# Whole kernel in raw Bass: eight-step graph Euler integration folded into a Horner polynomial, layernorm, masked four-head attention and a second layernorm, pipelined over five engines with hand-counted semaphores

A Trainium2 kernel in raw Bass, reviewed for correctness before it was run.

## The reference

~~~python
import numpy as np
import jax
import jax.numpy as jnp
def _softmax(x, axis=-1):
    return jax.nn.softmax(x, axis=axis)
def _gelu(x):
    return jax.nn.gelu(x, approximate=True)
def _silu(x):
    return jax.nn.silu(x)
def _sigmoid(x):
    return jax.nn.sigmoid(x)
def _layernorm(x, axis=-1, eps=1e-05):
    m = jnp.mean(x, axis=axis, keepdims=True)
    v = jnp.var(x, axis=axis, keepdims=True)
    return (x - m) / jnp.sqrt(v + eps)
def _scatter_add(tgt, idx, src, axis=0):
    return tgt.at[idx].add(src)
def _segment_sum(src, seg, n):
    return jax.ops.segment_sum(src, seg, n)
kernel_name = 'mk_adj_resnorm_d2_adj_r2_3a7ebd'
def setup_inputs(seed: int=0):
    np.random.seed(seed)
    _w = jnp.asarray
    def _rec_inputs():
        import jax
        import jax.numpy as jnp
        _gk = jax.random.key(seed)
        x = 7.22e-05 + 1 * jax.random.normal(jax.random.fold_in(_gk, 1), (16, 512, 128), jnp.float32)
        _a = jax.random.bernoulli(jax.random.fold_in(_gk, 2), 0.03125, (512, 512))
        _a = jnp.logical_or(_a, jnp.swapaxes(_a, -1, -2))
        _a = jnp.logical_or(_a, jnp.eye(512, dtype=bool))
        _af = _a.astype(jnp.float32)
        _af = _af * jax.random.uniform(jax.random.fold_in(_gk, 3), (512, 512), jnp.float32, 0.05, 0.000976562)
        adj = _af
        return (x, adj)
    x, adj = _rec_inputs()
    def _L0_gnn_setup():
        import jax, jax.numpy as jnp
        import numpy as np
        N_STEPS = 8
        SPATIAL_SCALE = 1.0
        key = jax.random.key(seed)
        ks = jax.random.split(key, 6)
        B, N, D = (32, 512, 128)
        x = jax.random.normal(ks[0], (B, N, D), dtype=jnp.float32)
        adj_mx = jax.random.uniform(ks[1], (N, N), dtype=jnp.float32) / N
        alpha_train = jnp.ones((N,), dtype=jnp.float32)
        w = jnp.eye(D, dtype=jnp.float32) + 0.01 * jax.random.normal(ks[2], (D, D), dtype=jnp.float32)
        d = jax.random.uniform(ks[3], (D,), dtype=jnp.float32)
        fc_in_w = jax.random.normal(ks[4], (D, D), dtype=jnp.float32) * (1.0 / np.sqrt(D))
        fc_in_b = jnp.zeros((D,), dtype=jnp.float32)
        return {'x': x, 'adj_mx': adj_mx, 'alpha_train': alpha_train, 'w': w, 'd': d, 'fc_in_w': fc_in_w, 'fc_in_b': fc_in_b, 'vt': 0}
    _L0_gnn_all = _L0_gnn_setup()
    _L0_gnn_in = {k: v for k, v in _L0_gnn_all.items() if k in ('alpha_train', 'w', 'd', 'fc_in_w', 'fc_in_b')}
    del _L0_gnn_all
    def _L1_gnn_setup():
        import jax, jax.numpy as jnp
        import numpy as np
        B, N, IN_DIM, OUT_DIM, H = (2, 2048, 128, 128, 4)
        HEAD_DIM = OUT_DIM // H
        EDGE_P = 0.01
        key = jax.random.key(seed)
        k1, k2, k3 = jax.random.split(key, 3)
        h = jax.random.normal(k1, (B, N, IN_DIM), dtype=jnp.float32)
        W = jax.random.normal(k2, (IN_DIM, 3 * OUT_DIM), dtype=jnp.float32) / np.sqrt(IN_DIM)
        adj = (jax.random.uniform(k3, (N, N)) < EDGE_P).astype(jnp.float32)
        adj = jnp.maximum(adj, jnp.eye(N, dtype=jnp.float32))
        return {'h': h, 'W': W, 'adj': adj}
    _L1_gnn_all = _L1_gnn_setup()
    _L1_gnn_in = {k: v for k, v in _L1_gnn_all.items() if k in ('W',)}
    del _L1_gnn_all
    return {'x': x, 'adj': adj, 'L0_gnn_alpha_train': _L0_gnn_in['alpha_train'], 'L0_gnn_w': _L0_gnn_in['w'], 'L0_gnn_d': _L0_gnn_in['d'], 'L0_gnn_fc_in_w': _L0_gnn_in['fc_in_w'], 'L0_gnn_fc_in_b': _L0_gnn_in['fc_in_b'], 'L1_gnn_W': _L1_gnn_in['W']}
def reference(x, adj, L0_gnn_alpha_train, L0_gnn_w, L0_gnn_d, L0_gnn_fc_in_w, L0_gnn_fc_in_b, L1_gnn_W):
    import jax
    import jax.numpy as jnp
    def _L0_gnn_ref(x, adj_mx, alpha_train, w, d, fc_in_w, fc_in_b, vt):
        import jax, jax.numpy as jnp
        import numpy as np
        N_STEPS = 8
        SPATIAL_SCALE = 1.0
        x0 = jax.lax.stop_gradient(x)
        h = jnp.einsum('bnd,ed->bne', x, fc_in_w) + fc_in_b
        alph = jax.nn.sigmoid(alpha_train)[:, None]
        d_clamped = jnp.clip(d, 0.0, 1.0)
        w_eff = w * d_clamped @ w.T
        dt = jnp.float32(SPATIAL_SCALE / N_STEPS)
        def euler_step(h, _):
            ax = jnp.einsum('nm,bmd->bnd', adj_mx, h)
            f = alph * 0.5 * (ax - h) + h @ w_eff - h + x0
            return (h + dt * f, None)
        h, _ = jax.lax.scan(euler_step, h, None, length=N_STEPS)
        return h
    def _L1_gnn_ref(h, W, adj):
        import jax, jax.numpy as jnp
        import numpy as np
        B, N, IN_DIM, OUT_DIM, H = (2, 2048, 128, 128, 4)
        HEAD_DIM = OUT_DIM // H
        EDGE_P = 0.01
        Bn, Nn, _ = h.shape
        qkv = h @ W
        qkv = qkv.reshape(Bn, Nn, 3, H, HEAD_DIM).transpose(2, 0, 3, 1, 4)
        q, k, v = (qkv[0], qkv[1], qkv[2])
        mask = jnp.where(adj == 0, -jnp.inf, 0.0)
        scores = jnp.einsum('bhid,bhjd->bhij', q, k) / np.sqrt(HEAD_DIM) + mask
        attn = jax.nn.softmax(scores, axis=-1)
        out = jnp.einsum('bhij,bhjd->bhid', attn, v)
        return out.transpose(0, 2, 1, 3).reshape(Bn, Nn, OUT_DIM)
    x = _layernorm(x + _L0_gnn_ref(x, adj, L0_gnn_alpha_train, L0_gnn_w, L0_gnn_d, L0_gnn_fc_in_w, L0_gnn_fc_in_b, 0), axis=-1)
    x = _layernorm(x + _L1_gnn_ref(x, L1_gnn_W, adj), axis=-1)
    return x
_drawn_inputs = setup_inputs
def setup_inputs(seed=0):
    import zlib
    import numpy as np
    out = dict(_drawn_inputs(seed))
    spreads = {'L0_gnn_alpha_train': (1.0, 0.2), 'L0_gnn_fc_in_b': (0.0, 0.1)}
    factors = {}
    for name, (base, spread) in spreads.items():
        noise = np.random.default_rng([zlib.crc32(name.encode()), seed]).standard_normal(out[name].shape)
        drawn = base * np.exp(spread * noise) if base else spread * noise
        out[name] = jnp.asarray(drawn.astype(out[name].dtype))
    for name, factor in factors.items():
        out[name] = (out[name] * factor).astype(out[name].dtype)
    return out
~~~

## The kernel

A first version; none has passed the check yet.

The eight linear Euler steps become a polynomial in the scaled adjacency, with feature-side coefficients `R_0..R_8` and bias rows built once in a preamble. Four batches at a time then run a Horner recurrence on the tensor engine, using float32r high/low splits to stay near fp32. Layernorm, QKV, masked softmax attention and the second layernorm of earlier batches are interleaved with that recurrence through one shared `EVENTS` order. Every cross-engine edge is a counting semaphore, and in the loops most targets are expressions of the loop registers.

~~~python
from contextlib import ExitStack
import concourse.bass as bass
from concourse import mybir
F32 = mybir.dt.float32
F32R = mybir.dt.float32r
ALU = mybir.AluOpType
ACT = mybir.ActivationFunctionType
B, N, D = 16, 512, 128
P = 128
NT = N // P
GB = 4
NG = B // GB
STEPS = 8
DT = 1.0 / STEPS
H = 4
HD = D // H
SCALE = HD ** -0.5
EPS = 1e-5
NEG = -1e30
SLOT = D + 2
RS = STEPS + 1
VW = 2 * HD + 2
KS = 3 * HD
IPG = STEPS // 2
TPI = 2 * NT
PREP = IPG
ATT = IPG + 1
UPG = 2 * NT + IPG * TPI
EVENTS = [
    ("TR", 0, 0), ("TR", 0, 1), ("S", 1, 0), ("S", 1, 1), ("LN1", 0, 0), ("L0", 0, 0),
    ("TR", 0, 2), ("TR", 0, 3), ("S", 1, 2), ("S", 1, 3), ("X1T", 0, 0), ("L0", 1, 0),
    ("PV", 0, 0), ("TR", 1, 0), ("TR", 1, 1), ("S", 2, 0), ("S", 2, 1), ("Q", 0, 0), ("L0", 2, 0),
    ("K", 0, 0), ("TR", 1, 2), ("TR", 1, 3), ("S", 2, 2), ("S", 2, 3), ("CB", 0, 0), ("L0", 3, 0),
    ("PV", 1, 0), ("TR", 2, 0), ("TR", 2, 1), ("S", 3, 0), ("S", 3, 1), ("L0", 4, 0),
    ("TR", 2, 2), ("TR", 2, 3), ("S", 3, 2), ("S", 3, 3), ("CB", 1, 0), ("L0", 5, 0),
    ("PV", 2, 0), ("TR", 3, 0), ("TR", 3, 1), ("S0", 0, 0), ("S0", 0, 1), ("L0", 6, 0),
    ("TR", 3, 2), ("TR", 3, 3), ("S0", 0, 2), ("S0", 0, 3), ("CB", 2, 0), ("L0", 7, 0),
    ("PV", 3, 0), ("V", 0, 0), ("CB", 3, 0), ("LN2", 0, 0),
]
PREP_KINDS = ("LN1", "X1T", "Q", "K", "V", "S0")
ATT_KINDS = ("TR", "S", "PV", "CB", "LN2")
M_KINDS = ("X1T", "Q", "K", "V", "CB")
def events(horner, prep, att):
    m = 0
    for kind, a, b in EVENTS:
        if kind == "L0" and not horner or kind in PREP_KINDS and not prep or kind in ATT_KINDS and not att:
            continue
        yield kind, a, b, m
        m += kind in M_KINDS
M_FULL = sum(k in M_KINDS for k, _, _ in EVENTS)
M_PREP = sum(k in M_KINDS and k in PREP_KINDS for k, _, _ in EVENTS)
def m_base(it, first):
    return 0 if first else M_PREP + M_FULL * (it - ATT)
def carry_waits(eng, passed):
    eng.sem_inc(passed, 1)
def run_iterations(eng, boundary, iteration, unroll=False):
    boundary(0)
    with eng.Fori(0, IPG) as j:
        iteration(0, j, True, False, False)
    boundary(1)
    iteration(1, 0, True, True, False)
    with eng.Fori(1, IPG) as j:
        iteration(1, j, True, True, True)
    def middle(g):
        boundary(g)
        with eng.Fori(0, IPG) as j:
            iteration(g, j, True, True, True)
    if unroll:
        for g in range(2, NG):
            middle(g)
    else:
        with eng.Fori(2, NG) as g:
            middle(g)
    boundary(NG)
    with eng.Fori(0, IPG) as j:
        iteration(NG, j, False, True, True)
    iteration(NG + 1, 0, False, False, True)
def gnn_kernel(nc, x, adj, alpha, w, d, fc_w, fc_b, w_qkv, out):
    with ExitStack() as ctx:
        def sb(name, shape, dt=F32):
            return ctx.enter_context(nc.sbuf_tensor(name, shape, dt))
        def sem(name):
            return ctx.enter_context(nc.semaphore(name))
        ident = sb("ident", [P, P])
        decay_ident = sb("decay_ident", [P, P])
        ones = sb("ones", [P, P], F32R)
        fold = sb("fold", [P, HD + 2])
        pick = sb("pick", [P, RS])
        mask = sb("mask", [P, NT, N])
        PTh = sb("PTh", [P, NT, N], F32R)
        PTl = sb("PTl", [P, NT, N], F32R)
        Rh = sb("Rh", [P, RS, D], F32R)
        Rl = sb("Rl", [P, RS, D], F32R)
        rb = sb("rb", [P, RS, D], F32R)
        Wh = sb("Wh", [P, 3 * D], F32R)
        Wl = sb("Wl", [P, 3 * D], F32R)
        w_sb = sb("w_sb", [P, D])
        wT = sb("wT", [P, D])
        wdT = sb("wdT", [P, D])
        Qm = sb("Qm", [P, D])
        W_sb = sb("W_sb", [P, 3 * D])
        dcol = sb("dcol", [P, 1])
        dclip = sb("dclip", [P, 1])
        alph = sb("alph", [P, NT])
        rate = sb("rate", [P, NT])
        nrate = sb("nrate", [P, NT])
        bcols = sb("bcols", [P, 64])
        brow = sb("brow", [P, D], F32R)
        xin = sb("xin", [P, GB, NT, D])
        xTh = sb("xTh", [P, GB, N], F32R)
        xTl = sb("xTl", [P, GB, N], F32R)
        Yh = sb("Yh", [P, 2, NT, N], F32R)
        Yl = sb("Yl", [P, 2, NT, N], F32R)
        u = sb("u", [P, NT, N])
        x1 = sb("x1", [P, NT, D])
        x1res = sb("x1res", [P, NT, D])
        x1Th = sb("x1Th", [P, N], F32R)
        x1Tl = sb("x1Tl", [P, N], F32R)
        qh = sb("qh", [P, N], F32R)
        ql = sb("ql", [P, N], F32R)
        kh = sb("kh", [P, N], F32R)
        kl = sb("kl", [P, N], F32R)
        Qs = sb("Qs", [P, H, N], F32R)
        Ks = sb("Ks", [P, H, N], F32R)
        V = sb("V", [P, NT * H, VW], F32R)
        Sm = sb("Sm", [P, 2, N])
        negmax = sb("negmax", [P, H * NT])
        E = sb("E", [P, 2, NT, N])
        ETh = sb("ETh", [P, NT, N], F32R)
        ETl = sb("ETl", [P, NT, N], F32R)
        oT = sb("oT", [P, 2, N])
        rec = sb("rec", [P, NT])
        att = sb("att", [P, NT, D])
        y = sb("y", [P, NT, D])
        stats = sb("stats", [P, 2, NT, 6])
        mv = sb("mv", [P, 2, NT, 2])
        var = sb("var", [P, 2, NT])
        rstd = sb("rstd", [P, 2, NT])
        minus_half = sb("minus_half", [P, NT])
        Rst = sb("Rst", [P, 2, RS + 1, SLOT])
        Padj = E[:, 0, :, :]
        def bank(name):
            return ctx.enter_context(nc.psum_tensor(name, [P, N], F32))
        psL = [bank("psL0"), bank("psL1")]
        psS = [bank("psS0"), bank("psS1")]
        psE = [bank("psE0"), bank("psE1")]
        psO = bank("psO")
        psM = bank("psM")
        R_BANKS = [psL[0], psL[1], psO]
        in_w = sem("in_w")
        in_adj = sem("in_adj")
        in_fc = sem("in_fc")
        in_qkv = sem("in_qkv")
        c_ident = sem("c_ident")
        c_pool = sem("c_pool")
        dve_passed = sem("dve_passed")
        pool_passed = sem("pool_passed")
        c_pow = sem("c_pow")
        c_vec = sem("c_vec")
        c_act = sem("c_act")
        c_pe = sem("c_pe")
        xin_in = sem("xin_in")
        l0_mm = sem("l0_mm")
        l0_hi = sem("l0_hi")
        l0_lo = sem("l0_lo")
        u_sum = sem("u_sum")
        x1_done = sem("x1_done")
        x1_kept = sem("x1_kept")
        m_mm = sem("m_mm")
        m_hi = sem("m_hi")
        m_ev = sem("m_ev")
        stacked = [sem(f"stacked{h}") for h in range(H)]
        s_mm = sem("s_mm")
        s_max = sem("s_max")
        s_exp = sem("s_exp")
        t_mm = sem("t_mm")
        t_hi = sem("t_hi")
        t_lo = sem("t_lo")
        o_mm = sem("o_mm")
        o_ev = sem("o_ev")
        r_done = sem("r_done")
        z_done = sem("z_done")
        y_done = sem("y_done")
        y_out = sem("y_out")
        ln = [sem("ln1"), sem("ln2")]
        root = [sem("root1"), sem("root2")]
        T_FREE = 2
        def f(ap):
            return ap.bitcast(F32)
        def unit0(it, g):
            return TPI * it + 2 * NT * (g + 1)
        def s_unit(a, h, i):
            return (a * H + h) * NT + i
        x_v = x.rearrange("b (t p) d -> p b t d", p=P)
        out_v = out.rearrange("b (t p) d -> p b t d", p=P)
        block = ctx.enter_context(nc.Block())
        @block.sync
        def _(sp):
            sp.dma_start(w_sb[:, :], w).then_inc(in_w, 16)
            sp.dma_start(dcol[:, :], d.rearrange("(p a) -> p a", a=1)).then_inc(in_w, 16)
            sp.dma_start(Rst[:, 0, 1, 0:D], fc_w).then_inc(in_fc, 16)
            sp.dma_start(Rst[:, 0, 1, D:D + 1], fc_b.rearrange("(p a) -> p a", a=1)).then_inc(in_fc, 16)
            sp.dma_start(Padj, adj.rearrange("(t p) m -> p t m", p=P)).then_inc(in_adj, 16)
            sp.dma_start(alph[:, :], alpha.rearrange("(t p) -> p t", p=P),
                         allow_slow_non_contiguous=True).then_inc(in_adj, 16)
            sp.dma_start(W_sb[:, :], w_qkv).then_inc(in_qkv, 16)
            sp.dma_start(xin[:, :, :, :], x_v[:, 0:GB]).then_inc(xin_in, 16)
            def boundary(g):
                if isinstance(g, int) and g >= NG - 1:
                    return
                sp.wait_ge(l0_mm, UPG * g + GB)
                sp.dma_start(xin[:, :, :, :], x_v[:, bass.ds((g + 1) * GB, GB)]).then_inc(xin_in, 16)
            def iteration(g, j, horner, prep, attend):
                it = g * IPG + j
                if prep:
                    first = not attend
                    k_at = next(m for kind, _, _, m in events(horner, prep, attend) if kind == "K")
                    sp.wait_ge(m_ev, m_base(it, first) + k_at + 1)
                    for h in range(H):
                        if attend:
                            sp.wait_ge(s_mm, s_unit(it - ATT, h, NT))
                        rows = slice(h * HD, (h + 1) * HD)
                        for r, (q, k) in enumerate(((qh, kh), (ql, kh), (qh, kl))):
                            at = slice(r * HD, (r + 1) * HD)
                            sp.dma_start(f(Qs[at, h, :]), f(q[rows, :])).then_inc(stacked[h], 16)
                            sp.dma_start(f(Ks[at, h, :]), f(k[rows, :])).then_inc(stacked[h], 16)
                if attend:
                    sp.wait_ge(y_done, it - ATT + 1)
                    sp.dma_start(out_v[:, bass.ds(it - ATT, 1)],
                                 y[:, :, :].rearrange("p (o t) d -> p o t d", o=1)).then_inc(y_out, 16)
            run_iterations(sp, boundary, iteration, unroll=True)
            sp.wait_ge(y_out, 16 * B)
        @block.gpsimd
        def _(pool):
            nc.gpsimd.memset(ident[:, :], 0.0).then_inc(c_ident, 1)
            pool.wait_ge(c_ident, 1)
            nc.gpsimd.affine_select(out=ident[:, :], in_=ident[:, :], compare_op=ALU.not_equal, fill=1.0,
                                    base=0, pattern=[[-1, P]], channel_multiplier=1).then_inc(c_ident, 1)
            nc.gpsimd.memset(Rst[:, 1, 1:RS + 1, :], 0.0).then_inc(c_pool, 1)
            nc.gpsimd.memset(Rst[:, 0, 2:RS + 1, :], 0.0)
            nc.gpsimd.memset(Rst[:, 0, 1, D + 1:SLOT], 0.0).then_inc(c_pool, 1)
            nc.gpsimd.memset(Rst[:, :, 0, :], 0.0).then_inc(c_pool, 1)
            nc.gpsimd.memset(pick[:, :], 0.0).then_inc(c_pool, 1)
            nc.gpsimd.memset(bcols[:, :], 0.0).then_inc(c_pool, 1)
            nc.gpsimd.memset(f(rb[:, :, :]), 0.0).then_inc(c_pool, 1)
            nc.gpsimd.memset(f(ones[:, :]), 1.0).then_inc(c_pool, 1)
            nc.gpsimd.memset(f(V[:, :, 2 * HD:VW]), 1.0).then_inc(c_pool, 1)
            nc.gpsimd.memset(fold[:, :], 0.0).then_inc(c_pool, 1)
            nc.gpsimd.memset(minus_half[:, :], -0.5).then_inc(c_pow, 1)
            pool.wait_ge(c_pow, 1)
            pool.wait_ge(c_pool, 9)
            for half in range(2):
                nc.gpsimd.affine_select(out=pick[:, :], in_=pick[:, :], compare_op=ALU.not_equal, fill=1.0,
                                        base=-(RS - 1) - 32 * half, pattern=[[1, RS]],
                                        channel_multiplier=1).then_inc(c_pool, 1)
                pool.wait_ge(c_pool, 10 + half)
            for half in range(3):
                cols = slice(HD, HD + 1) if half == 2 else slice(0, HD)
                nc.gpsimd.affine_select(out=fold[:, cols], in_=fold[:, cols], compare_op=ALU.not_equal,
                                        fill=1.0, base=-HD * half, pattern=[[-1, cols.stop - cols.start]],
                                        channel_multiplier=1).then_inc(c_pool, 1)
                pool.wait_ge(c_pool, 12 + half)
            def boundary(g):
                if isinstance(g, int) and g == 0:
                    return
                for t in range(NT):
                    pool.wait_ge(l0_lo, UPG * g - NT + t + 1)
                    if t == 0:
                        pool.wait_ge(x1_done, (g - 1) * GB)
                    nc.gpsimd.tensor_tensor(u[:, t, :], f(Yh[:, 0, t, :]), f(Yl[:, 0, t, :]),
                                            ALU.add).then_inc(u_sum, 1)
            def inverse_root(which, count):
                pool.wait_ge(ln[which], 3 * count + 3)
                nc.gpsimd.tensor_tensor(rstd[:, which, :], var[:, which, :], minus_half[:, :],
                                        ALU.pow).then_inc(root[which], 1)
            def iteration(g, j, horner, prep, attend):
                it = g * IPG + j
                if prep:
                    batch = it - PREP
                    inverse_root(0, batch)
                    pool.wait_ge(x1_done, batch + 1)
                    pool.wait_ge(z_done, batch)
                    carry_waits(pool, pool_passed)
                    nc.gpsimd.tensor_copy(x1res[:, :, :], x1[:, :, :]).then_inc(x1_kept, 1)
                if attend:
                    inverse_root(1, it - ATT)
            run_iterations(pool, boundary, iteration)
        @block.scalar
        def _(act):
            act.wait_ge(in_adj, 32)
            nc.scalar.activation(rate[:, :], alph[:, :], ACT.Tanh, scale=0.5).then_inc(c_act, 1)
            act.wait_ge(in_qkv, 16)
            nc.scalar.activation(Wh[:, :], W_sb[:, :], ACT.Copy).then_inc(c_act, 1)
            for m in range(NT):
                act.wait_ge(c_pe, 2 + STEPS + 1 + m)
                nc.scalar.activation(PTh[:, m, :], (psS + psE)[m][:, :], ACT.Copy).then_inc(c_act, 1)
            for c in range(3):
                q0, q1 = 4 * c, min(4 * c + 4, RS)
                act.wait_ge(c_pe, 2 + STEPS + NT + 2 + c)
                nc.scalar.activation(Rh[:, q0:q1, :], R_BANKS[c][:, 0:(q1 - q0) * D].rearrange(
                    "p (q d) -> p q d", d=D), ACT.Copy).then_inc(c_act, 1)
            def high(bank_ap, dst):
                return nc.scalar.activation(dst, bank_ap, ACT.Copy)
            def boundary(g):
                if isinstance(g, int) and g == NG:
                    return
                for n in range(GB):
                    act.wait_ge(l0_mm, UPG * g + n + 1)
                    high(psL[n % 2][:, :], xTh[:, n, :]).then_inc(l0_hi, 1)
                for t in range(NT):
                    act.wait_ge(l0_mm, UPG * g + GB + t + 1)
                    if not isinstance(g, int) or g > 0:
                        act.wait_ge(u_sum, (g - 1) * NT + t + 1)
                    high(psL[t % 2][:, :], Yh[:, 0, t, :]).then_inc(l0_hi, 1)
            def exponential(a, h, i, fresh):
                s = s_unit(a, h, i)
                act.wait_ge(s_max, s + 1)
                if not fresh:
                    act.wait_ge(t_mm, s_unit(a, h - 1, 0))
                nc.scalar.activation(E[:, h % 2, i, :], Sm[:, i % 2, :], ACT.Exp, scale=-1.0,
                                     bias=negmax[:, h * NT + i:h * NT + i + 1]).then_inc(s_exp, 1)
            def iteration(g, j, horner, prep, attend):
                it = g * IPG + j
                a, p = it - ATT, it - PREP
                hi = 0
                for kind, n, i, m in events(horner, prep, attend):
                    if kind == "L0":
                        act.wait_ge(l0_mm, unit0(it, g) + n + 1)
                        high(psL[n % 2][:, :], Yh[:, 1 - n // NT, n % NT, :]).then_inc(l0_hi, 1)
                    elif kind in ("X1T", "Q", "K", "V"):
                        act.wait_ge(m_mm, m_base(it, not attend) + m + 1)
                        if kind == "X1T":
                            dst, src = x1Th[:, :], psM[:, :]
                        elif kind == "V":
                            dst, src = V[:, :, 0:HD], psM[:, :].rearrange("p (a d) -> p a d", d=HD)
                        else:
                            dst, src = (qh if kind == "Q" else kh)[:, :], psM[:, :]
                            if kind == "Q":
                                for h in range(H):
                                    act.wait_ge(stacked[h], 6 * 16 * p)
                        high(src, dst).then_inc(m_hi, 1)
                    elif kind == "S":
                        exponential(a, n, i, False)
                    elif kind == "S0":
                        exponential(p, 0, i, not attend)
                    elif kind == "TR":
                        act.wait_ge(t_mm, s_unit(a, n, i) + 1)
                        high(psE[i % 2][:, :], ETh[:, i, :]).then_inc(t_hi, 1)
                    elif kind == "PV":
                        act.wait_ge(o_mm, a * H + n + 1)
                        nc.scalar.activation(oT[0:2 * HD + 1, n % 2, :], psO[0:2 * HD + 1, :],
                                             ACT.Copy).then_inc(o_ev, 1)
            run_iterations(act, boundary, iteration)
        @block.tensor
        def _(pe):
            mm = nc.tensor.matmul
            pe.wait_ge(c_ident, 2)
            pe.wait_ge(in_w, 32)
            nc.tensor.transpose(psM[:, 0:D], w_sb[:, :], ident[:, :]).then_inc(c_pe, 1)
            pe.wait_ge(c_vec, 3)
            mm(psM[:, 0:D], wdT[:, :], wT[:, :], start=True, stop=True).then_inc(c_pe, 1)
            pe.wait_ge(in_fc, 32)
            pe.wait_ge(c_pool, 3)
            for t in range(STEPS):
                pe.wait_ge(c_vec, 5 + t)
                for c in range(t // 3 + 1):
                    k0, k1 = 3 * c, min(3 * c + 3, t + 1)
                    last = mm(R_BANKS[c][:, 0:(k1 - k0) * SLOT], Qm[:, :],
                              Rst[:, t % 2, 1 + k0:1 + k1, :], start=True, stop=True)
                last.then_inc(c_pe, 1)
            pe.wait_ge(c_vec, 5 + STEPS + 1)
            for m in range(NT):
                for t in range(NT):
                    last = nc.tensor.transpose((psS + psE)[m][:, t * P:(t + 1) * P],
                                               Padj[:, t, m * P:(m + 1) * P], ident[:, :])
                last.then_inc(c_pe, 1)
            pe.wait_ge(c_vec, 5 + STEPS + 2)
            mm(psM[0:64, 0:D], bcols[:, :], ident[:, :], start=True, stop=True).then_inc(c_pe, 1)
            for c in range(3):
                for q in range(4 * c, min(4 * c + 4, RS)):
                    last = nc.tensor.transpose(R_BANKS[c][:, (q - 4 * c) * D:(q - 4 * c + 1) * D],
                                               Rst[:, STEPS % 2, RS - q, 0:D], ident[:, :])
                last.then_inc(c_pe, 1)
            pe.wait_ge(c_vec, 5 + STEPS + 10)
            def coefficient(bank_ap, q, t, alone):
                mm(bank_ap, ones[:, :], bcast_mid(rb[:, q, :]), start=True, stop=False)
                for b in range(GB):
                    cols = bank_ap[:, b * D:(b + 1) * D]
                    nodes = slice(t * P, (t + 1) * P)
                    mm(cols, xTh[:, b, nodes], Rh[:, q, :], start=False, stop=False)
                    mm(cols, xTh[:, b, nodes], Rl[:, q, :], start=False, stop=False)
                    last = mm(cols, xTl[:, b, nodes], Rh[:, q, :], start=False,
                              stop=alone and b == GB - 1)
                return last
            def bcast_mid(ap):
                return bass.AP(ap.tensor, ap.offset, [list(ap.ap[0]), [0, GB], list(ap.ap[-1])])
            def boundary(g):
                if isinstance(g, int) and g == NG:
                    return
                fresh = isinstance(g, int) and g == 0
                pe.wait_ge(xin_in, 16 * (g + 1))
                for b in range(GB):
                    if not fresh or b >= 2:
                        pe.wait_ge(l0_lo, UPG * g + b - 1)
                    for t in range(NT):
                        last = nc.tensor.transpose(psL[b % 2][:, t * P:(t + 1) * P],
                                                   xin[:, b, t, :], ident[:, :])
                    last.then_inc(l0_mm, 1)
                for t in range(NT):
                    pe.wait_ge(l0_lo, UPG * g + GB + t - (t > 0))
                    coefficient(psL[t % 2][:, :], slice(0, 1), t, True).then_inc(l0_mm, 1)
            def horner_tile(g, j, n):
                step, t = n // NT, n % NT
                unit = unit0(g * IPG + j, g) + n
                pe.wait_ge(l0_lo, unit - 1)
                coefficient(psL[n % 2][:, :], bass.ds(2 * j + 1 + step, 1), t, False)
                for k in range(NT):
                    if t == 0 and k == NT - 1:
                        pe.wait_ge(l0_lo, unit)
                    nodes = slice(t * P, (t + 1) * P)
                    mm(psL[n % 2][:, :], PTh[:, k, nodes], Yh[:, step, k, :], start=False, stop=False)
                    mm(psL[n % 2][:, :], PTh[:, k, nodes], Yl[:, step, k, :], start=False, stop=False)
                    last = mm(psL[n % 2][:, :], PTl[:, k, nodes], Yh[:, step, k, :],
                              start=False, stop=(k == NT - 1))
                last.then_inc(l0_mm, 1)
            def scores(a, h, i, fresh):
                s = s_unit(a, h, i)
                if i == 0:
                    pe.wait_ge(stacked[h], 6 * 16 * (a + 1))
                if not fresh or i >= 2:
                    pe.wait_ge(s_max, s - 1)
                mm(psS[i % 2][:, :], Qs[0:KS, h, i * P:(i + 1) * P], Ks[0:KS, h, :],
                   start=True, stop=True).then_inc(s_mm, 1)
            def iteration(g, j, horner, prep, attend):
                it = g * IPG + j
                a, p = it - ATT, it - PREP
                for kind, n, i, m in events(horner, prep, attend):
                    if kind in M_KINDS:
                        pe.wait_ge(m_ev, m_base(it, not attend) + m)
                    if kind == "L0":
                        horner_tile(g, j, n)
                    elif kind == "X1T":
                        pe.wait_ge(x1_done, p + 1)
                        for t in range(NT):
                            last = nc.tensor.transpose(psM[:, t * P:(t + 1) * P], x1[:, t, :], ident[:, :])
                        last.then_inc(m_mm, 1)
                    elif kind in ("Q", "K"):
                        cols = slice(0, D) if kind == "Q" else slice(D, 2 * D)
                        mm(psM[:, :], Wh[:, cols], x1Th[:, :], start=True, stop=False)
                        mm(psM[:, :], Wh[:, cols], x1Tl[:, :], start=False, stop=False)
                        mm(psM[:, :], Wl[:, cols], x1Th[:, :], start=False, stop=True).then_inc(m_mm, 1)
                    elif kind == "V":
                        cols = slice(2 * D, 3 * D)
                        for t in range(NT):
                            nodes = slice(t * P, (t + 1) * P)
                            mm(psM[:, nodes], x1Th[:, nodes], Wh[:, cols], start=True, stop=False)
                            mm(psM[:, nodes], x1Th[:, nodes], Wl[:, cols], start=False, stop=False)
                            last = mm(psM[:, nodes], x1Tl[:, nodes], Wh[:, cols], start=False, stop=True)
                        last.then_inc(m_mm, 1)
                    elif kind == "S":
                        scores(a, n, i, False)
                    elif kind == "S0":
                        scores(p, 0, i, not attend)
                    elif kind == "TR":
                        r = s_unit(a, n, i)
                        if i == 0:
                            pe.wait_ge(s_exp, s_unit(a, n, NT))
                        pe.wait_ge(t_lo, r - 1 + T_FREE)
                        for t in range(NT):
                            last = nc.tensor.transpose(psE[i % 2][:, t * P:(t + 1) * P],
                                                       E[:, n % 2, t, i * P:(i + 1) * P], ident[:, :])
                        last.then_inc(t_mm, 1)
                    elif kind == "PV":
                        pe.wait_ge(t_lo, s_unit(a, n, NT) + T_FREE)
                        pe.wait_ge(o_ev, a * H + n)
                        if n == 0:
                            pe.wait_ge(m_ev, m_base(it, False))
                        for t in range(NT):
                            for part in (ETh, ETl):
                                last = mm(psO[0:2 * HD + 1, :], V[:, t * H + n, 0:2 * HD + 1], part[:, t, :],
                                          start=(t == 0 and part is ETh), stop=(t == NT - 1 and part is ETl))
                        last.then_inc(o_mm, 1)
                    elif kind == "CB":
                        pe.wait_ge(o_ev, a * H + n + 1)
                        for t in range(NT):
                            last = mm(psM[:, t * (HD + 1):(t + 1) * (HD + 1)],
                                      oT[0:2 * HD + 1, n % 2, t * P:(t + 1) * P],
                                      fold[0:2 * HD + 1, 0:HD + 1], start=True, stop=True)
                        last.then_inc(m_mm, 1)
            run_iterations(pe, boundary, iteration)
        @block.vector
        def _(dve):
            V_ = nc.vector
            dve.wait_ge(in_w, 32)
            V_.tensor_scalar(dclip[:, :], dcol[:, :], 0.0, 1.0, ALU.max, ALU.min).then_inc(c_vec, 1)
            dve.wait_ge(c_pe, 1)
            dve.wait_ge(c_vec, 1)
            V_.tensor_copy(wT[:, :], psM[:, 0:D]).then_inc(c_vec, 1)
            V_.tensor_scalar(wdT[:, :], psM[:, 0:D], dclip[:, 0:1], None, ALU.mult).then_inc(c_vec, 1)
            dve.wait_ge(c_ident, 2)
            dve.wait_ge(c_pool, 3)
            for par in range(2):
                V_.tensor_scalar(Rst[:, par, 0, 0:D], ident[:, :], DT, None, ALU.mult)
            V_.tensor_scalar(decay_ident[:, :], ident[:, :], 1.0 - DT, None, ALU.mult).then_inc(c_vec, 1)
            dve.wait_ge(c_vec, 4)
            dve.wait_ge(c_pe, 2)
            V_.scalar_tensor_tensor(out=Qm[:, :], in0=psM[:, 0:D], scalar=DT, in1=decay_ident[:, :],
                                    op0=ALU.mult, op1=ALU.add).then_inc(c_vec, 1)
            dve.wait_ge(in_fc, 32)
            for t in range(STEPS):
                old, new = t % 2, (t + 1) % 2
                dve.wait_ge(c_pe, 2 + t + 1)
                dve.wait_ge(c_vec, 5 + t)
                for c in range(t // 3 + 1):
                    k0, k1 = 3 * c, min(3 * c + 3, t + 1)
                    V_.tensor_tensor(Rst[:, new, 1 + k0:1 + k1, :],
                                     R_BANKS[c][:, 0:(k1 - k0) * SLOT].rearrange("p (k s) -> p k s", s=SLOT),
                                     Rst[:, old, k0:k1, :], ALU.add)
                V_.tensor_copy(Rst[:, new, 2 + t, :], Rst[:, old, 1 + t, :]).then_inc(c_vec, 1)
            done = 5 + STEPS
            dve.wait_ge(in_adj, 32)
            dve.wait_ge(c_act, 1)
            V_.tensor_scalar(mask[:, :, :], Padj, 0.0, NEG, ALU.is_equal, ALU.mult)
            V_.tensor_scalar(nrate[:, :], rate[:, :], -DT / 4, -DT / 4, ALU.mult, ALU.add)
            V_.tensor_scalar(rate[:, :], rate[:, :], DT / 4, DT / 4, ALU.mult, ALU.add).then_inc(r_done, 1)
            dve.wait_ge(r_done, 1)
            for t in range(NT):
                ins = V_.tensor_scalar(Padj[:, t, :], Padj[:, t, :], rate[:, t:t + 1], None, ALU.mult)
            ins.then_inc(r_done, 1)
            dve.wait_ge(r_done, 2)
            for t in range(NT):
                diag = Padj[:, t, t * P:(t + 1) * P]
                ins = V_.scalar_tensor_tensor(out=diag, in0=ident[:, :], scalar=nrate[:, t:t + 1], in1=diag,
                                              op0=ALU.mult, op1=ALU.add)
            ins.then_inc(c_vec, 1)
            done += 1
            dve.wait_ge(c_pool, 14)
            dve.wait_ge(c_vec, done - 1)
            last_r = Rst[:, STEPS % 2]
            for rows in (0, 32):
                V_.tensor_copy(bcols[:, rows:rows + RS], last_r[:, 1:1 + RS, D])
            V_.tensor_tensor(last_r[:, 1, 0:D], last_r[:, 1, 0:D], ident[:, :], ALU.add).then_inc(c_vec, 1)
            done += 1
            dve.wait_ge(c_act, 2)
            V_.tensor_tensor(Wl[:, :], W_sb[:, :], f(Wh[:, :]), ALU.subtract).then_inc(c_vec, 1)
            done += 1
            for m in range(NT):
                dve.wait_ge(c_act, 3 + m)
                ins = V_.tensor_tensor(PTl[:, m, :], (psS + psE)[m][:, :], f(PTh[:, m, :]), ALU.subtract)
            ins.then_inc(c_vec, 1)
            done += 1
            dve.wait_ge(c_pe, 2 + STEPS + NT + 1)
            V_.tensor_copy(brow[0:64, :], psM[0:64, 0:D]).then_inc(c_vec, 1)
            done += 1
            dve.wait_ge(c_vec, done)
            V_.tensor_tensor(brow[32:64, :], psM[32:64, 0:D], f(brow[32:64, :]), ALU.subtract).then_inc(c_vec, 1)
            done += 1
            dve.wait_ge(c_vec, done)
            for q in range(RS):
                ins = V_.tensor_scalar(rb[0:64, q, :], f(brow[0:64, :]), pick[0:64, q:q + 1], None, ALU.mult)
            ins.then_inc(c_vec, 1)
            done += 1
            for c in range(3):
                q0, q1 = 4 * c, min(4 * c + 4, RS)
                dve.wait_ge(c_act, 3 + NT + c)
                V_.tensor_tensor(Rl[:, q0:q1, :], R_BANKS[c][:, 0:(q1 - q0) * D].rearrange(
                    "p (q d) -> p q d", d=D), f(Rh[:, q0:q1, :]), ALU.subtract).then_inc(c_vec, 1)
                done += 1
            assert done == 5 + STEPS + 10, done
            V_.memset(rec[:, :], 0.0).then_inc(t_lo, T_FREE)
            def low(bank_ap, hi, dst):
                return V_.tensor_tensor(dst, bank_ap, f(hi), ALU.subtract)
            def boundary(g):
                if isinstance(g, int) and g == NG:
                    return
                for n in range(GB):
                    dve.wait_ge(l0_hi, UPG * g + n + 1)
                    low(psL[n % 2][:, :], xTh[:, n, :], xTl[:, n, :]).then_inc(l0_lo, 1)
                for t in range(NT):
                    dve.wait_ge(l0_hi, UPG * g + GB + t + 1)
                    low(psL[t % 2][:, :], Yh[:, 0, t, :], Yl[:, 0, t, :]).then_inc(l0_lo, 1)
            def layernorm(which, count, src, dst, before_write):
                s = ln[which]
                for t in range(NT):
                    ins = V_.bn_stats(stats[:, which, t, :], src(t))
                ins.then_inc(s, 1)
                dve.wait_ge(s, 3 * count + 1)
                carry_waits(dve, dve_passed)
                for t in range(NT):
                    ins = V_.bn_aggr(mv[:, which, t, :], stats[:, which, t, :])
                ins.then_inc(s, 1)
                dve.wait_ge(s, 3 * count + 2)
                V_.tensor_scalar(var[:, which, :], mv[:, which, :, 1], EPS, None, ALU.add).then_inc(s, 1)
                dve.wait_ge(root[which], count + 1)
                before_write()
                for t in range(NT):
                    ins = V_.tensor_scalar(dst[:, t, :], src(t), mv[:, which, t, 0:1],
                                           rstd[:, which, t:t + 1], ALU.subtract, ALU.mult)
                return ins
            def maximum(a, h, i, fresh):
                s = s_unit(a, h, i)
                at = h * NT + i
                dve.wait_ge(s_mm, s + 1)
                if not fresh or i >= 2:
                    dve.wait_ge(s_exp, s - 1)
                carry_waits(dve, dve_passed)
                V_.tensor_tensor_reduce(out=Sm[:, i % 2, :], in0=psS[i % 2][:, :], in1=mask[:, i, :],
                                        scale=-SCALE, scalar=3e38, op0=ALU.add, op1=ALU.min,
                                        accum_out=negmax[:, at:at + 1]).then_inc(s_max, 1)
            def iteration(g, j, horner, prep, attend):
                it = g * IPG + j
                a, p = it - ATT, it - PREP
                hi = 0
                for kind, n, i, m in events(horner, prep, attend):
                    if kind == "L0":
                        dve.wait_ge(l0_hi, unit0(it, g) + n + 1)
                        to = 1 - n // NT
                        low(psL[n % 2][:, :], Yh[:, to, n % NT, :], Yl[:, to, n % NT, :]).then_inc(l0_lo, 1)
                    elif kind == "LN1":
                        dve.wait_ge(u_sum, g * NT)
                        def x1_free():
                            dve.wait_ge(x1_kept, p)
                        layernorm(0, p, lambda t: u[:, t, bass.ds(j * D, D)], x1, x1_free).then_inc(x1_done, 1)
                    elif kind in ("X1T", "Q", "K", "V"):
                        hi += 1
                        dve.wait_ge(m_hi, 4 * p + hi)
                        if kind == "V":
                            low(psM[:, :].rearrange("p (a d) -> p a d", d=HD), V[:, :, 0:HD],
                                V[:, :, HD:2 * HD]).then_inc(m_ev, 1)
                        else:
                            h_, l_ = {"X1T": (x1Th, x1Tl), "Q": (qh, ql), "K": (kh, kl)}[kind]
                            low(psM[:, :], h_[:, :], l_[:, :]).then_inc(m_ev, 1)
                    elif kind == "S":
                        maximum(a, n, i, False)
                    elif kind == "S0":
                        maximum(p, 0, i, not attend)
                    elif kind == "TR":
                        dve.wait_ge(t_hi, s_unit(a, n, i) + 1)
                        low(psE[i % 2][:, :], ETh[:, i, :], ETl[:, i, :]).then_inc(t_lo, 1)
                    elif kind == "CB":
                        o = psM[:, 0:NT * (HD + 1)].rearrange("p (t c) -> p t c", c=HD + 1)
                        dve.wait_ge(m_mm, m_base(it, False) + m + 1)
                        V_.reciprocal(rec[:, :], o[:, :, HD]).then_inc(r_done, 1)
                        dve.wait_ge(r_done, 2 + a * H + n + 1)
                        r_b = bass.AP(rec, 0, [list(rec[:, :].ap[0]), [1, NT], [0, HD]])
                        V_.tensor_tensor(att[:, :, n * HD:(n + 1) * HD], o[:, :, 0:HD], r_b,
                                         ALU.mult).then_inc(m_ev, 1)
                    elif kind == "LN2":
                        dve.wait_ge(m_ev, m_base(it, False) + m)
                        dve.wait_ge(x1_kept, a + 1)
                        V_.tensor_tensor(att[:, :, :], att[:, :, :], x1res[:, :, :], ALU.add).then_inc(z_done, 1)
                        dve.wait_ge(z_done, a + 1)
                        def y_free():
                            dve.wait_ge(y_out, 16 * a)
                        layernorm(1, a, lambda t: att[:, t, :], y, y_free).then_inc(y_done, 1)
            run_iterations(dve, boundary, iteration)
_INS = ["x", "adj", "L0_gnn_alpha_train", "L0_gnn_w", "L0_gnn_d", "L0_gnn_fc_in_w", "L0_gnn_fc_in_b", "L1_gnn_W"]
def kernel(**inputs):
    import numpy as _np
    import concourse.bacc as _bacc
    from concourse import mybir as _mybir
    from concourse.bass_utils import run_bass_kernel_spmd as _run
    nc = _bacc.Bacc("TRN2", target_bir_lowering=False, num_devices=1)
    arrays, args = {}, []
    for name in _INS:
        a = _np.ascontiguousarray(inputs[name])
        arrays[f"in_{name}_dram"] = a
        args.append(nc.dram_tensor(f"in_{name}_dram", a.shape, _mybir.dt.from_np(a.dtype), kind="ExternalInput").ap())
    args.append(nc.dram_tensor("out_0_dram", (B, N, D), _mybir.dt.float32, kind="ExternalOutput").ap())
    gnn_kernel(nc, *args)
    r = _run(nc, [arrays], core_ids=[0])
    return r.results[0]["out_0_dram"]
~~~

## The check

The check is the build for the chip, then a run in the instruction-level simulator with its race detector on. The run must end, and the outputs must be finite and agree with the reference within bounds. The ways it can end:

A. it passes
B. a data race: two accesses to the same memory (SBUF, PSUM or DRAM) that nothing orders, a PSUM bank conflict among them
C. a semaphore race: a wait that different increments can meet, or an increment or clear that is not ordered with a wait and can change what the wait sees
D. deadlock or hang: instructions wait on each other for ever, whether the build finds the cycle, the simulator stops, or the run times out
E. NaN or inf turns up in an output or on the way
F. wrong values: finite, but they differ from the reference by more than the check allows
G. a read of memory that was never written or still holds another tile's data, or an access out of bounds
H. the build refuses the kernel: no space, an operand or instruction that the hardware rules do not allow, or a check of the builder such as low-precision accumulation
I. the chip stops the program with an error

## The review, before the run

**Space.** The SBUF tensors add up to about 206,000 bytes per partition. The Trainium skill's page "SBUF — State Buffer" leaves about 208 KiB (212,992 bytes) after the descriptor scratch. PSUM uses exactly eight 2 KiB banks.

**Preamble counts.**
- `c_vec` reaches 5 at `Qm`, 13 after the eight steps and 23 at the end. The `assert` agrees, and PE waits for 23.
- `c_pe` gives 10 after the steps, 11–14 for the adjacency transposes, 15 for the bias and 16–18 for R. ACT waits `11+m` and `16+c`; DVE waits 15 for the bias.
- `c_pool` ends at 14, and DVE waits 14 before using `pick` and `bcols`. `ones`, `fold` and the ones columns of `V` reach PE transitively through `c_vec`.
- `Padj` aliases `E[:, 0]`. ACT has waited on `c_pe` 18 before its first exponential, so the adjacency transposes are finished.

**psL, xT, Y.** A group has 40 units, and `unit0` = 40g+8j+8. Unit u uses bank u%2, and PE waits `l0_lo` ≥ u−1, which frees unit u−2. Tile 0 of a step adds `l0_lo` ≥ unit before k=3, so all four source tiles exist. ACT overwrites `Yh[:, 0]` at a boundary only after `u_sum` ≥ 4(g−1)+t+1. Pool rewrites `u` only after `x1_done` ≥ 4(g−1).

**psM.** A first iteration makes 4 events, a full one 8, the last one 4: 4+120+4 = 128. PE waits `m_ev` before every write. ACT waits `m_mm`, and DVE waits `m_hi` ≥ 4p+hi or `m_mm`.

**Scores and E.** `psS` and `Sm` alternate and wait for s−2. `E[:, h%2]` waits `t_mm` ≥ `s_unit(a, h-1, 0)`, meaning head h−2 is fully transposed. For `S0` that is 16p−4, satisfied by the head-2 transposes earlier in the order.

**ET, psO, oT, V.** The `t_lo` offset of 2 keeps the first wait at 1. `PV` of head n−1 precedes `TR` of head n on PE, so `ETh` and `ETl` are free. `CB` of n−2 precedes `PV` of n, so `oT` is free. `V` is rewritten only after PV 3, and the next iteration waits on `m_ev`.

**Stacking DMAs.** Each `stacked[h]` gains 6·16 per batch. SP waits `s_mm` before overwriting head h, and ACT waits `stacked[h]` ≥ 96p before rewriting `qh`. PE waits for the full 96(a+1). No later increment can satisfy an earlier wait. `y_out` and `xin_in` have only one transfer in flight.

**Deadlock.** All engines walk one order and every wait points backwards in it. Pool holds at `z_done` ≥ p while DVE's LN2 needs `x1_kept` ≥ a+1 = p, which the previous iteration supplied. Pool then copies and computes `root[1]`. The drain iteration it=20 uses `m_base` 124 and fits.

**Written bits.** The broadcast bias matmul has `start=True` over all 512 columns, so later accumulations land on set bits. The V groups run one after another on disjoint columns. That matches the bank-wide clear described in the skill's "PSUM — Partial Sum Buffer".

**Mathematics.** R is kept transposed: `Qm.T @ R_k^T + R_{k-1}^T`, with slot 0 equal to DT·I. Index q holds `R_{8-q}`, `pick` selects row 8−q (and 40−q for the low half), and I is added to `R_0` for the residual. The rate is DT/4·(1+tanh(α/2)). The softmax uses the minimum of the negated scores as its bias; masked entries become exp(−1.8e29) = 0 and the diagonal keeps the sum nonzero. Head layout and population variance match the reference.

**Least trusted.**
- `nrate` reads `rate`, then the next DVE instruction overwrites `rate` with no semaphore between. In-order streaming may make this write-after-read harmless on the chip, but a strict detector might object.
- float32r operands written through an F32 view (`f(ones)`, the `Qs`/`Ks` DMAs) could offend a builder check, as could `then_inc(t_lo, T_FREE)` with 2.
- `bcast_mid` must preserve a dynamic offset.

None of these shows a concrete failure.

Chances: A 0.62, B 0.10, C 0.03, D 0.04, E 0.01, F 0.06, G 0.02, H 0.11, I 0.01.

Forecast: A

## The result

The version passed the check.

## Why

No earlier try and no run with a part left out is shown. The explanation therefore rests on the code and on one pass with the race detector on. Every "slip" below is not run.

**Horner tiles.** Unit u writes `psL[u % 2]`, and `pe.wait_ge(l0_lo, unit - 1)` means units 0 to u−2 have been evacuated, so the bank is free. That same count covers source tiles 0 to 2 of a new step but not tile 3. The extra `pe.wait_ge(l0_lo, unit)` at `t == 0 and k == NT - 1` covers tile 3. Without it the matmuls could read `Yl[:, step, 3, :]` while DVE is still writing it.

**`Yh[:, 0]` and `u`.** At a boundary Pool adds `Yh` and `Yl` into `u` while ACT prepares to overwrite `Yh[:, 0]`. PE's `l0_mm` says nothing about Pool. `act.wait_ge(u_sum, (g - 1) * NT + t + 1)` is the edge that orders the two.

**Score banks.** `pe.wait_ge(s_max, s - 1)` means DVE has read unit s−2, the last user of the bank. Between `("S", 1, 1)` and `("S", 1, 2)` no other wait on PE implies this. One less in that target would let PE write `psS[0]` while DVE still reads it.

**Stacking DMAs.** `act.wait_ge(stacked[h], 6 * 16 * p)` protects `qh` from being rewritten under SP's copies. By the `Q` event, heads 0 and 1 of batch p−1 have been scored and head 2 has been started, so their copies are known to be finished. Head 3 is scored later, so its wait is needed. On the other side, `sp.wait_ge(s_mm, s_unit(it - ATT, h, NT))` keeps SP from replacing `Qs` and `Ks` before PE has read them. Each wait on `stacked[h]` asks for the full total of the transfers issued so far, 96 per batch and head.

**`x1res`.** Pool waits `z_done` ≥ p before copying batch p over batch p−1, and DVE's LN2 waits `x1_kept` ≥ a+1. With a = p−1 the copy that LN2 needs was made in the previous iteration. A target of p+1 in Pool would hang, because that increment comes only from the next iteration's LN2.

**The shared bank `psM`.** `M_PREP` is 4 and `M_FULL` is 8, so `m_base` starts at 4 for it = 5 and is 124 for it = 20. The raised counts are 4 + 15·8 + 4 = 128. A base of 8 at it = 5 would leave PE waiting for 8 with only 4 raised.

**Transposes.** The first `TR` waits `t_lo` ≥ 1. The `rec` memset supplies 2 through `T_FREE`. Without that increment the wait would never be met, since the first `low` on `psE` comes after the transpose.

**Values.** The masked scores become exp of about −1.8e29, which is 0, and the diagonal of the adjacency keeps each row sum positive. The split `qh·kh + ql·kh + qh·kl` is stacked in matching row order in `Qs` and `Ks`.

**What stays open.** The pass does not show how far inside the value bounds the result lies. It does not show what `carry_waits` contributes, since no run without it is shown. Some waits look redundant: `exponential`'s wait on `t_mm` is already implied by the `TR` events that ACT passes earlier in `EVENTS`. The pass cannot tell a needed wait from a spare one.

## On a chip

The pass does not show how a chip rounds the float32r high/low splits, on which nothing is shown. It also does not show what the chip's table-based `Exp` does to the value margin: the Trainium skill's page "ScalarE: Activation LUTs" reports a measured error of up to 165 ULP for it on inputs in [1,2), and up to 187 ULP computed from the tables over [-10,10].

## The review in hindsight

The forecast was right. What decided it was turning each wait into a unit number: `unit0` = 40g+8j+8 with u−2 for the banks, 4+120+4 = 128 for `psM`, and 96 per batch for `stacked[h]`. Those numbers settle the reuse of the `psL` and `psM` banks and of the stacking buffers.

One step was too broad: "All engines walk one order and every wait points backwards in it." ACT, PE and DVE step through `events`; SP merely looks up the number of `K` in it, and Pool does not use it. Pool and SP have their own fixed order. Pool was then checked separately for a hang, but SP was not. SP waits for head 3's `s_mm` before it reaches the `y_done` store. That does not hang, because what the head-3 scores of batch a need from SP, the head-3 copies included, was issued in earlier iterations.

The doubt about `nrate` and `rate` was fair to raise. DVE also writes `att` in the next iteration's `CB` after its own LN2 read it, but that pair is ordered: the wait in between on `r_done` of the reciprocal is on a DVE instruction later than that read. The detector accepted the kernel with these pairs in it. The other doubts, the F32 views of float32r tensors, the increment of 2 on `t_lo` and `bcast_mid` with a dynamic offset, were left open in the review and caused no failure.

## What to carry to other kernels

In a hand-synchronised pipeline, turn every wait target into "which unit has finished" and check it at the first trip, a steady trip and the drain. Check engines that do not follow the shared event list on their own, because the list says nothing about their order. Where a DMA reads a buffer that an engine will rewrite, look for a wait on the full total of every transfer issued, and find which of those waits is not already implied by waits passed before it.
